# Reworked schedule for the last two query tiles: chunked probability transposes across two PSUM banks, attention ahead of the feed-forward, transposed hidden layer for both tiles, and a split gate step

A Trainium2 kernel in raw Bass, reviewed for correctness before it was run.

## The reference

~~~python
import numpy as np
import jax
import jax.numpy as jnp
def _softmax(x, axis=-1):
    return jax.nn.softmax(x, axis=axis)
def _gelu(x):
    return jax.nn.gelu(x, approximate=True)
def _silu(x):
    return jax.nn.silu(x)
def _sigmoid(x):
    return jax.nn.sigmoid(x)
def _layernorm(x, axis=-1, eps=1e-05):
    m = jnp.mean(x, axis=axis, keepdims=True)
    v = jnp.var(x, axis=axis, keepdims=True)
    return (x - m) / jnp.sqrt(v + eps)
def _scatter_add(tgt, idx, src, axis=0):
    return tgt.at[idx].add(src)
def _segment_sum(src, seg, n):
    return jax.ops.segment_sum(src, seg, n)
kernel_name = 'mk_xattn_ffn_d1_seqx_r4_524858'
def setup_inputs(seed: int=0):
    np.random.seed(seed)
    _w = jnp.asarray
    def _rec_inputs():
        import jax
        import jax.numpy as jnp
        _rk = jax.random.key(seed)
        x = -0.000125 + 0.9999 * jax.random.normal(jax.random.fold_in(_rk, 1), (2, 1024, 256), jnp.float32)
        _lenS = 1024 - jax.random.randint(jax.random.fold_in(_rk, 7), (2,), 0, max(1, 1024 // 4) + 1, jnp.int32)
        _lenS2 = 77 - jax.random.randint(jax.random.fold_in(_rk, 8), (2,), 0, max(1, 77 // 4) + 1, jnp.int32)
        _ctx_768P = jax.random.normal(jax.random.fold_in(_rk, 11), (2, 16, 192), jnp.float32)
        _ctx_768c = jax.random.dirichlet(jax.random.fold_in(_rk, 511), 0.3 * jnp.ones((16,), jnp.float32), (2, 77))
        _ctx_768t = jnp.einsum('bsk,bkd->bsd', _ctx_768c, _ctx_768P)
        _ctx_768t = _ctx_768t * jax.lax.rsqrt(jnp.mean(jnp.square(_ctx_768t)) + 1e-12) * 0.953939
        ctx_768 = -0.000191848 + 0.999787 * (_ctx_768t + 0.3 * jax.random.normal(jax.random.fold_in(_rk, 611), (2, 77, 192), jnp.float32))
        return (x, ctx_768)
    x, ctx_768 = _rec_inputs()
    def _L0_xattn_setup():
        import jax, jax.numpy as jnp
        import numpy as np
        NUM_HEADS = 8
        DIM_HEAD = 128
        SCALE = DIM_HEAD ** (-0.25)
        key = jax.random.key(seed)
        ks = jax.random.split(key, 7)
        B, Tq, Dq = (8, 1024, 256)
        Tk, Dc = (256, 192)
        inner = NUM_HEADS * DIM_HEAD
        s = lambda d: 1.0 / np.sqrt(d)
        return {'x': jax.random.normal(ks[0], (B, Tq, Dq), jnp.float32), 'context': jax.random.normal(ks[1], (B, Tk, Dc), jnp.float32), 'Wq': jax.random.normal(ks[2], (Dq, inner), jnp.float32) * s(Dq), 'Wk': jax.random.normal(ks[3], (Dc, inner), jnp.float32) * s(Dc), 'Wv': jax.random.normal(ks[4], (Dc, inner), jnp.float32) * s(Dc), 'Wo': jax.random.normal(ks[5], (inner, Dq), jnp.float32) * s(inner), 'bo': jnp.zeros((Dq,), jnp.float32)}
    _L0_xattn_all = _L0_xattn_setup()
    _L0_xattn_in = {k: v for k, v in _L0_xattn_all.items() if k in ('Wq', 'Wk', 'Wv', 'Wo', 'bo')}
    del _L0_xattn_all
    def _L0_ffn_setup():
        import jax, jax.numpy as jnp
        import numpy as np
        D_MODEL = 256
        EXPERT_DIM = 128
        N_EXPERTS = 8
        TOP_K = 2
        def _sq_relu(h):
            return jnp.square(jax.nn.relu(h))
        key = jax.random.key(seed)
        ks = jax.random.split(key, 6)
        s = 0.02
        x = jax.random.normal(ks[0], (2, 512, D_MODEL), dtype=jnp.float32)
        Ws1 = jax.random.normal(ks[1], (D_MODEL, EXPERT_DIM), dtype=jnp.float32) * s
        Ws2 = jax.random.normal(ks[2], (EXPERT_DIM, D_MODEL), dtype=jnp.float32) * s
        W1 = jax.random.normal(ks[3], (N_EXPERTS, D_MODEL, EXPERT_DIM), dtype=jnp.float32) * s
        W2 = jax.random.normal(ks[4], (N_EXPERTS, EXPERT_DIM, D_MODEL), dtype=jnp.float32) * s
        Wr = jax.random.normal(ks[5], (D_MODEL, N_EXPERTS), dtype=jnp.float32) * s
        return {'x': x, 'Ws1': Ws1, 'Ws2': Ws2, 'W1': W1, 'W2': W2, 'Wr': Wr}
    _L0_ffn_all = _L0_ffn_setup()
    _L0_ffn_in = {k: v for k, v in _L0_ffn_all.items() if k in ('Ws1', 'Ws2', 'W1', 'W2', 'Wr')}
    del _L0_ffn_all
    return {'x': x, 'ctx_768': ctx_768, 'L0_xattn_Wq': _L0_xattn_in['Wq'], 'L0_xattn_Wk': _L0_xattn_in['Wk'], 'L0_xattn_Wv': _L0_xattn_in['Wv'], 'L0_xattn_Wo': _L0_xattn_in['Wo'], 'L0_xattn_bo': _L0_xattn_in['bo'], 'L0_ffn_Ws1': _L0_ffn_in['Ws1'], 'L0_ffn_Ws2': _L0_ffn_in['Ws2'], 'L0_ffn_W1': _L0_ffn_in['W1'], 'L0_ffn_W2': _L0_ffn_in['W2'], 'L0_ffn_Wr': _L0_ffn_in['Wr']}
def reference(x, ctx_768, L0_xattn_Wq, L0_xattn_Wk, L0_xattn_Wv, L0_xattn_Wo, L0_xattn_bo, L0_ffn_Ws1, L0_ffn_Ws2, L0_ffn_W1, L0_ffn_W2, L0_ffn_Wr):
    import jax
    import jax.numpy as jnp
    def _L0_xattn_ref(x, context, Wq, Wk, Wv, Wo, bo):
        import jax, jax.numpy as jnp
        import numpy as np
        NUM_HEADS = 8
        DIM_HEAD = 128
        SCALE = DIM_HEAD ** (-0.25)
        B, Tq, _ = x.shape
        Tk = context.shape[1]
        h, C = (NUM_HEADS, DIM_HEAD)
        q = (x @ Wq).reshape(B, Tq, h, C) * SCALE
        k = (context @ Wk).reshape(B, Tk, h, C) * SCALE
        v = (context @ Wv).reshape(B, Tk, h, C)
        attn = jax.nn.softmax(jnp.einsum('bqhc,bkhc->bhqk', q, k), axis=-1)
        out = jnp.einsum('bhqk,bkhc->bqhc', attn, v).reshape(B, Tq, h * C)
        return out @ Wo + bo
    def _L0_ffn_ref(x, Ws1, Ws2, W1, W2, Wr):
        import jax, jax.numpy as jnp
        import numpy as np
        D_MODEL = 256
        EXPERT_DIM = 128
        N_EXPERTS = 8
        TOP_K = 2
        def _sq_relu(h):
            return jnp.square(jax.nn.relu(h))
        shape = x.shape
        xf = x.reshape(-1, D_MODEL)
        out_shared = _sq_relu(xf @ Ws1) @ Ws2
        logits = xf @ Wr
        top_vals, top_idx = jax.lax.top_k(logits, TOP_K)
        rw = jax.nn.softmax(top_vals.astype(jnp.float32), axis=-1).astype(x.dtype)
        onehot = jax.nn.one_hot(top_idx, N_EXPERTS, dtype=x.dtype)
        prob = jnp.einsum('tk,tke->te', rw, onehot)
        prob = jnp.trunc(prob)
        h = _sq_relu(jnp.einsum('td,edf->tef', xf, W1))
        y = jnp.einsum('tef,efd->ted', h, W2)
        out_routed = jnp.einsum('ted,te->td', y, prob)
        return (out_shared + out_routed).reshape(shape)
    x = x + _L0_xattn_ref(_layernorm(x, axis=-1), ctx_768, L0_xattn_Wq, L0_xattn_Wk, L0_xattn_Wv, L0_xattn_Wo, L0_xattn_bo)
    x = x + _L0_ffn_ref(_layernorm(x, axis=-1), L0_ffn_Ws1, L0_ffn_Ws2, L0_ffn_W1, L0_ffn_W2, L0_ffn_Wr)
    return x
_drawn_inputs = setup_inputs
def setup_inputs(seed=0):
    import zlib
    import numpy as np
    out = dict(_drawn_inputs(seed))
    spreads = {'L0_xattn_bo': (0.0, 0.1)}
    factors = {}
    for name, (base, spread) in spreads.items():
        noise = np.random.default_rng([zlib.crc32(name.encode()), seed]).standard_normal(out[name].shape)
        drawn = base * np.exp(spread * noise) if base else spread * noise
        out[name] = jnp.asarray(drawn.astype(out[name].dtype))
    for name, factor in factors.items():
        out[name] = (out[name] * factor).astype(out[name].dtype)
    return out
~~~

## The kernel before

This version passed the check below.

Parts that the change does not touch are left out, as marked.

~~~python
from contextlib import ExitStack
import concourse.bass as bass
from concourse import mybir
from concourse.alu_op_type import AluOpType as ALU
F32 = mybir.dt.float32
F32R = mybir.dt.float32r
I32 = mybir.dt.int32
ACT = mybir.ActivationFunctionType
X = mybir.AxisListType.X
P = 128
EPS = 1e-5
def live(t, tiles):
    return not isinstance(t, int) or 0 <= t < tiles
def program(nc, x, x_t, ctx_t, wq_t, wk, wv, wo, bo, ws1, ws2, w1, w2, wr, out):
    B, TQ, D = x.shape
    TK = ctx_t.shape[1] // B
    DC = ctx_t.shape[0]
    H = wk.shape[1] // P
    E, _, FE = w1.shape
    DCH = D // P
    CP = DC // 2
    BK = B * TK
    HK = H * TK
    HALF = H // 2 * TK
    KC = -(-HK // P)
    KLAST = HK - (KC - 1) * P
    TILES = B * TQ // P
    TG = TILES // 4
    NL = FE + E
    SCALE2 = float(P) ** -0.5
    assert B == 2 and FE == P and TILES % 4 == 0 and HALF <= 512 and KC == 5 and DCH == 2
    GATE_STEPS = 8
    WARM_UP = 10
    PB = (KC - 1) * P
    XO = P
    HO = XO + D
    assert PB == 512 and HO + P <= 512
    with ExitStack() as ctx:
        def sb(name, shape, dt=F32):
            return ctx.enter_context(nc.sbuf_tensor(name, shape, dt))
        def psum(name, shape):
            return ctx.enter_context(nc.psum_tensor(name, shape, F32))
        def sem(name):
            return ctx.enter_context(nc.semaphore(name))
# ... lines 45 to 53 left out
        a_lo = sb("a_lo", [P, DCH, B, HK], F32R)
        u_hi = sb("u_hi", [P, B, KC, D], F32R)
        u_lo = sb("u_lo", [P, B, KC, D], F32R)
        bo_sb = sb("bo_sb", [P, D])
# ... lines 58 to 151 left out
        xb_ready = sem("xb_ready")
        pt_done, g_done = sem("pt_done"), sem("g_done")
        pthi_ready, ptlo_ready = sem("pthi_ready"), sem("ptlo_ready")
        pthi_last, ptlo_last = sem("pthi_last"), sem("ptlo_last")
        g_ready = sem("g_ready")
        o_ready = sem("o_ready")
        x1_ready = sem("x1_ready")
        x1_kept = sem("x1_kept")
        bn2_done, mv2_done, var2_done, rvar2_done = (sem(n) for n in ("bn2_done", "mv2_done", "var2_done", "rvar2_done"))
        f_ready = sem("f_ready")
        last_ready = sem("last_ready")
        last_logits = sem("last_logits")
        relu_done, h2_ready = sem("relu_done"), sem("h2_ready")
        top_done, logits_done = sem("top_done"), sem("logits_done")
        gap_done = sem("gap_done")
        y_ready = sem("y_ready")
        gs = sem("gs")
        r_x, r_xt, r_xtc, r_h, r_hc, r_y, r_relu, r_acc, r_out, r_dve = (sem(n) for n in ("r_x", "r_xt", "r_xtc", "r_h", "r_hc", "r_y", "r_relu", "r_acc", "r_out", "r_dve"))
        def g_columns(t):
            return XO, (HO if isinstance(t, int) and t == 1 else HO + P)
        x_rows = x.rearrange("b (n p) d -> p n b d", p=P)
        out_rows = out.rearrange("b (n p) d -> p n b d", p=P)
        xt_rows = x_t.rearrange("(c p) (b n) -> p c b n", p=P, b=B)
        y_pairs = y_sb[:, :, :].rearrange("p (n b) d -> p n b d", b=B)
        x_pairs = x_sb[:, :, :].rearrange("p (n b) d -> p n b d", b=B)
        NB = TQ // P
        GB = NB // 4
        def pairs(eng, first, last, step):
            with eng.Fori(first // 2, last // 2) as j:
                for par in range(2):
                    step(2 * j + par, par)
        def wait_apart(eng, semaphore, count):
            eng.wait_ge(const_ready, 4)
# ... lines 185 to 187 left out
        def _(sp):
# ... lines 189 to 200 left out
            load_x(0)
            sp.dma_start(wsr_sb[:, :, 0:FE], ws1.rearrange("(c p) f -> p c f", p=P)).then_inc(wsr_in, 16)
            sp.dma_start(wsr_sb[:, :, FE:NL], wr.rearrange("(c p) e -> p c e", p=P)).then_inc(wsr_in, 16)
            sp.dma_start(wo_sb[:, :, :], wo.rearrange("(h p) d -> p h d", p=P)).then_inc(wo_in, 16)
            sp.dma_start(bo_sb[:, :], bo.rearrange("(a d) -> a d", a=1).broadcast_to([P, D])).then_inc(bo_in, 16)
            sp.dma_start(ws2_sb[:, :], ws2).then_inc(ws2_in, 16)
            for i in range(1, 4):
                load_x(i)
# ... lines 209 to 211 left out
            def store(k):
                sp.wait_ge(y_ready, 2 * k + 2)
                sp.dma_start(out_rows[:, k, :, :], y_sb[:, bass.ds(2 * k, 2), :]).then_inc(y_out, 16)
            keep_x1(0)
# ... lines 216 to 218 left out
            for b in range(B):
                sp.wait_ge(y_ready, 2 * (NB - 1) + b + 1)
                sp.dma_start(out_rows[:, NB - 1, b, :], y_sb[:, 2 * (NB - 1) + b, :]).then_inc(y_out, 16)
            sp.wait_ge(y_out, 16 * (NB + 1))
            sp.wait_ge(gs, GATE_STEPS)
            any_open = sp.value_load(flag[0:1, 0:1], min_val=0, max_val=1)
            with sp.If(any_open > 0):
# ... lines 226 to 233 left out
        def _(pe):
# ... lines 235 to 241 left out
            def make_a():
                for h in range(H):
# ... lines 244 to 252 left out
                    mm.then_inc(a_ready, 1)
            def u_chunk(b, c, to):
                rows = P if c < KC - 1 else KLAST
                heads = [h for h in range(H) if h * TK < c * P + rows and (h + 1) * TK > c * P]
# ... lines 257 to 265 left out
            def three(out_ap, hi, lo, rhs_hi, rhs_lo, first, last):
                pe.matmul(out_ap, hi, rhs_hi, start=first, stop=False)
                pe.matmul(out_ap, lo, rhs_hi, start=False, stop=False)
                return pe.matmul(out_ap, hi, rhs_lo, start=False, stop=last)
            def scores(t, par, parts=((0, 0), (0, 1), (1, 0), (1, 1))):
                if parts[0] == (0, 0):
                    pe.wait_ge(xt_ready, t + 1)
                    if not isinstance(t, int) or t >= 2:
                        pe.wait_ge(exp_done, 2 * t - 2)
                for half, c in parts:
                    if isinstance(t, int) and t == 0 and c == 0:
                        pe.wait_ge(alo_ready, (half + 1) * H // 2)
                    cols = slice(half * HALF, (half + 1) * HALF)
                    mm = three(s_ps[:, 2 * par + half, 0:HALF], xt_hi[:, par, c, :], xt_lo[:, par, c, :],
                               a_hi[:, c, par, cols], a_lo[:, c, par, cols], c == 0, c == DCH - 1)
                if parts[-1] == (1, 1):
                    mm.then_inc(s_ready, 1)
            def transposes(t, par):
                if live(t, TILES):
                    pe.wait_ge(probs_ready, 2 * t + 1)
                    for c in range(KC):
                        if (c + 1) * P > HALF and c * P <= HALF:
                            pe.wait_ge(probs_ready, 2 * t + 2)
                        to = g_ps[:, c * P:(c + 1) * P]
                        mm = pe.transpose(to, probs[:, par, c * P:(c + 1) * P], ident[:, :])
                        if c == KC - 2:
                            mm.then_inc(pt_done, 1)
                if live(t - 2, TILES):
                    pe.wait_ge(h2_ready, t - 1)
                    mm = pe.transpose(g_ps[:, PB + HO:PB + HO + P], h2[:, par, :], ident[:, :])
                return mm
            def transposes_x1(t, par, mm):
                if live(t - 1, TILES):
                    pe.wait_ge(x1_ready, t)
                    for c in range(DCH):
                        mm = pe.transpose(g_ps[:, PB + XO + c * P:PB + XO + (c + 1) * P],
                                          x1_tr[:, 1 - par, c * P:(c + 1) * P], ident[:, :])
                mm.then_inc(g_done, 1)
            def ffn(t, par):
                pe.wait_ge(g_ready, t)
                if not isinstance(t, int) or t >= 2:
                    pe.wait_ge(logits_done, t - 1)
                if not isinstance(t, int) or t >= 3:
                    pe.wait_ge(y_ready, t - 2)
                if live(t - 2, TILES):
                    pe.matmul(f_ps[:, 0:D], g_sb[:, D:D + P], ws2_sb[:, :], start=True, stop=True)
                for c in range(DCH):
                    mm = pe.matmul(f_ps[:, D:D + NL], g_sb[:, c * P:(c + 1) * P], wsr_c[:, c, :],
                                   start=c == 0, stop=c == DCH - 1)
                mm.then_inc(f_ready, 1)
            def attention(t, par):
                if isinstance(t, int) and t < 2:
                    pe.wait_ge(ulo_ready[t], 2)
                    if t == 0:
                        pe.wait_ge(ulo_ready[1], 2)
                        pe.wait_ge(ulastlo_ready, 1)
                pe.wait_ge(ptlo_ready, t + 1)
                for c in range(KC):
                    if c == KC - 1:
                        pe.wait_ge(ptlo_last, t + 1)
                    k = slice(0, P if c < KC - 1 else KLAST)
                    mm = three(o_ps[:, 0:D], pt_hi[k, c * P:(c + 1) * P], pt_lo[k, c * P:(c + 1) * P],
                               u_hi[k, par, c, :], u_lo[k, par, c, :], c == 0, c == KC - 1)
                mm.then_inc(o_ready, 1)
            def step(t, par):
                mm = transposes(t, par)
                if live(t + 2, TILES) and live(t - 1, TILES):
                    scores(t + 2, par, ((0, 0),))
                    transposes_x1(t, par, mm)
                    scores(t + 2, par, ((0, 1), (1, 0), (1, 1)))
                else:
                    transposes_x1(t, par, mm)
                    if live(t + 2, TILES):
                        scores(t + 2, par)
                if live(t - 1, TILES):
                    ffn(t, par)
                attention(t, par)
            pe.wait_ge(fill_ready, 1)
            for _ in range(WARM_UP):
                pe.matmul(f_ps[:, 0:P], mean_of[:, :], mean_of[:, :], start=True, stop=True)
            pe.wait_ge(ctx_in, 16)
            pe.wait_ge(wk_in, 16)
# ... lines 348 to 354 left out
            for c in range(DCH):
                mm = pe.matmul(f_ps[:, 0:NL], mean_of[:, :], wsr_sb[:, c, :], start=c == 0, stop=c == DCH - 1)
            mm.then_inc(wmean_ready, 1)
            pe.wait_ge(wo_in, 16)
            make_u(0, 0, once_banks[0])
            make_u(0, 1, once_banks[1])
            for b in range(B):
                mm = u_chunk(b, KC - 1, o_ps[:, b * D:(b + 1) * D])
            mm.then_inc(ulast_ready, 1)
            scores(1, 1)
            pe.wait_ge(wsr_ready, 1)
            make_u(1, 0, f_ps)
            pe.wait_ge(ulastlo_ready, 1)
            make_u(1, 1, o_ps)
            pe.wait_ge(const_ready, 4)
            pe.wait_ge(ulo_ready[0], 2)
            step(0, 0)
            pe.wait_ge(ws2_in, 16)
            step(1, 1)
            pairs(pe, 2, TILES - 2, step)
            for t in range(TILES - 2, TILES):
                step(t, t % 2)
            transposes_x1(TILES, 0, transposes(TILES, 0))
            pe.wait_ge(g_ready, TILES)
            pe.wait_ge(logits_done, TILES - 1)
            pe.wait_ge(y_ready, TILES - 2)
            for c in range(DCH):
                mm = pe.matmul(f_ps[:, D:D + P], wsr_c[:, c, 0:FE], g_sb[:, c * P:(c + 1) * P], start=c == 0, stop=c == DCH - 1)
            mm.then_inc(f_ready, 1)
            pe.matmul(s_ps[:, 0, 0:D], g_sb[:, D:D + P], ws2_sb[:, :], start=True, stop=True).then_inc(last_ready, 1)
            for c in range(DCH):
                mm = pe.matmul(s_ps[:, 1, 0:E], g_sb[:, c * P:(c + 1) * P], wsr_c[:, c, FE:NL], start=c == 0, stop=c == DCH - 1)
            mm.then_inc(last_logits, 1)
            pe.wait_ge(h2_ready, TILES)
            pe.matmul(s_ps[:, 2, 0:D], h2[:, 1, :], ws2_sb[:, :], start=True, stop=True).then_inc(last_ready, 1)
            pe.wait_ge(gs, GATE_STEPS - 2)
            pe.matmul(o_ps[0:1, 0:1], gate_any[:, 0:1], mean_of[:, 0:1], start=True, stop=True).then_inc(gs, 1)
            pe.wait_ge(gs, GATE_STEPS)
            any_open = pe.value_load(flag[0:1, 0:1], min_val=0, max_val=1)
            with pe.If(any_open > 0):
                pe.wait_ge(w12_in, 32)
                with pe.Fori(0, TILES) as t:
                    pe.wait_ge(r_x, t + 1)
                    for c in range(DCH):
                        mm = pe.transpose(g_ps[:, c * P:(c + 1) * P], xn[:, c * P:(c + 1) * P], ident[:, :])
                    mm.then_inc(r_xt, 1)
                    pe.wait_ge(r_xtc, t + 1)
                    for e in range(E):
                        for c in range(DCH):
                            mm = pe.matmul(s_ps[:, e // 4, (e % 4) * P:(e % 4 + 1) * P], w1_sb[:, e, c, :], xnt[:, c, :],
                                           start=c == 0, stop=c == DCH - 1)
                    mm.then_inc(r_h, 1)
                    pe.wait_ge(r_hc, t + 1)
                    for e in range(E):
                        mm = pe.matmul(routed_banks[e // 2][:, (e % 2) * D:(e % 2 + 1) * D], hr[:, e, :], w2_sb[:, e, :],
                                       start=True, stop=True)
                    mm.then_inc(r_y, 1)
        @block.scalar
        def _(act):
            def copy_transposes(t, par):
                if live(t, TILES):
                    act.wait_ge(pt_done, t + 1)
                    act.activation(pt_hi[:, 0:PB], g_ps[:, 0:PB], ACT.Copy).then_inc(pthi_ready, 1)
                act.wait_ge(g_done, t + 1)
                if live(t - 1, TILES):
                    lo, hi = g_columns(t)
                    act.activation(g_sb[:, lo - XO:hi - XO], g_ps[:, PB + lo:PB + hi], ACT.Copy).then_inc(g_ready, 1)
                if live(t, TILES):
                    act.activation(pt_hi[:, PB:PB + P], g_ps[:, PB:PB + P], ACT.Copy).then_inc(pthi_last, 1)
            def exps(t, par, half):
                if half == 0:
                    act.wait_ge(negmax_ready, t + 1)
                for h in range(half * H // 2, (half + 1) * H // 2):
                    e = act.activation(probs[:, par, h * TK:(h + 1) * TK],
                                       s_ps[:, 2 * par + half, (h - half * H // 2) * TK:(h - half * H // 2 + 1) * TK],
                                       ACT.Exp, bias=neg_max[:, par, h:h + 1], scale=rstd1[:, bass.ds(t, 1)],
                                       accum_out=sums[:, par, h:h + 1])
                e.then_inc(exp_done, 1)
            def relu(t, par):
                act.wait_ge(f_ready, t + 1)
                act.activation(h_relu[:, par, :], f_ps[:, D:D + FE], ACT.Relu).then_inc(relu_done, 1)
            def step(t, par):
                copy_transposes(t, par)
                if live(t + 1, TILES) and not (isinstance(t, int) and t == 0):
                    exps(t + 1, 1 - par, 1)
                if live(t - 1, TILES):
                    relu(t - 1, 1 - par)
                if live(t + 2, TILES):
                    exps(t + 2, par, 0)
            def hi_of_u(b, i, bank):
                act.wait_ge(u_ready[b], i + 1)
                act.activation(u_hi[:, b, 2 * i:2 * i + 2, :].rearrange("p c d -> p (c d)"), bank[:, :], ACT.Copy).then_inc(uhi_ready[b], 1)
            for g in range(H // 2):
                act.wait_ge(kt_ready, g + 1)
                act.activation(kt_sb[:, 2 * g:2 * g + 2, :].rearrange("p h n -> p (h n)"), s_ps[:, g, 0:2 * BK],
                               ACT.Copy, scale=SCALE2).then_inc(kt_copied, 1)
            act.wait_ge(fill_ready, 2)
            vt_heads = vt_sb[:, :, 0:H * (P + TK)].rearrange("p b (h n) -> p h b n", h=H)
            for g in range(H // 2):
                act.wait_ge(vt_ready, g + 1)
                for h in (2 * g, 2 * g + 1):
                    v = act.activation(vt_heads[:, h, :, P:P + TK],
                                       once_banks[g][:, (h % 2) * BK:(h % 2 + 1) * BK].rearrange("p (b n) -> p b n", b=B), ACT.Copy)
                v.then_inc(vt_copied, 1)
            for h in range(H):
                act.wait_ge(a_ready, h + 1)
                act.activation(a_hi[:, :, :, h * TK:(h + 1) * TK],
                               once_banks[h % 4][:, 0:DCH * BK].rearrange("p (c b k) -> p c b k", c=DCH, b=B),
                               ACT.Copy).then_inc(ahi_ready, 1)
            hi_of_u(0, 0, once_banks[0])
            exps(0, 0, 0)
            hi_of_u(0, 1, once_banks[1])
            act.wait_ge(ulast_ready, 1)
            act.activation(u_hi[0:KLAST, :, KC - 1, :], o_ps[0:KLAST, :].rearrange("p (b d) -> p b d", b=B),
                           ACT.Copy).then_inc(ulasthi_ready, 1)
            exps(0, 0, 1)
            exps(1, 1, 0)
            hi_of_u(1, 0, f_ps)
            exps(1, 1, 1)
            hi_of_u(1, 1, o_ps)
            step(0, 0)
            step(1, 1)
            pairs(act, 2, TILES - 2, step)
            for t in range(TILES - 2, TILES + 1):
                step(t, t % 2)
            act.wait_ge(gs, 2)
            act.activation(gap_e[:, :], gap_s[:, :], ACT.Exp).then_inc(gs, 1)
            act.wait_ge(gs, GATE_STEPS)
            any_open = act.value_load(flag[0:1, 0:1], min_val=0, max_val=1)
            with act.If(any_open > 0):
                with act.Fori(0, TILES) as t:
                    act.wait_ge(r_xt, t + 1)
                    act.activation(xnt, g_ps[:, 0:D].rearrange("p (c n) -> p c n", c=DCH), ACT.Copy).then_inc(r_xtc, 1)
                    act.wait_ge(r_h, t + 1)
                    for i in range(2):
                        a = act.activation(hr[:, 4 * i:4 * i + 4, :].rearrange("p e n -> p (e n)"), s_ps[:, i, :], ACT.Relu)
                    a.then_inc(r_relu, 1)
        @block.gpsimd
        def _(pool):
            def turned_x(t, par):
                if isinstance(t, int) and t % (2 * GB) == 0:
                    pool.wait_ge(xt_in[t // (2 * GB)], 32)
                if not isinstance(t, int) or t >= 2:
                    pool.wait_ge(s_ready, t - 1)
                src = xt_sb[:, :, par, bass.ds((t // 2) * P if isinstance(t, int) else block_col(t, par), P)]
                if isinstance(t, int) and t < 2:
                    pool.tensor_copy(xt_hi[:, par, :, :], src).then_inc(xthi_first, 1)
                    pool.wait_ge(xthi_first, t + 1)
                else:
                    pool.tensor_copy(xt_hi[:, par, :, :], src).then_inc(xthi_done, 1)
                    wait_apart(pool, xthi_done, t - 1)
                pool.tensor_tensor(xt_lo[:, par, :, :], src, xt_hi[:, par, :, :].bitcast(F32), ALU.subtract).then_inc(xt_ready, 1)
            def block_col(t, par):
                return (t - par) * (P // 2)
            def rstd_x(i):
                pool.wait_ge(var1_done, i + 1)
                at = slice(i * TG, (i + 1) * TG)
                pool.tensor_tensor(rstd1[:, at], var1[:, at], pow_neg[:, :], ALU.pow).then_inc(rstd1_done, 1)
            def normalise(t, par, half):
                pool.wait_ge(recip_ready, 2 * t + half + 1)
                rows = probs[:, par, half * HALF:(half + 1) * HALF].rearrange("p (h k) -> p h k", k=TK)
                hs = slice(half * H // 2, (half + 1) * H // 2)
                pool.tensor_tensor(rows, rows, recip[:, par, hs].unsqueeze(2).broadcast_to([P, H // 2, TK]),
                                   ALU.mult).then_inc(probs_ready, 1)
            def step(t, par):
                normalise(t, par, 0)
                if live(t + 2, TILES):
                    turned_x(t + 2, par)
                normalise(t, par, 1)
                pool.tensor_tensor(xb_sb[:, par, :], x_sb[:, t, :], bo_sb[:, :], ALU.add).then_inc(xb_ready, 1)
            pool.memset(ident[:, :], 0.0).then_inc(const_ready, 1)
            pool.memset(pow_neg[:, :], -0.5).then_inc(const_ready, 1)
            pool.memset(pow_pos[:, :], 0.5).then_inc(const_ready, 1)
            pool.wait_ge(const_ready, 3)
            pool.affine_select(out=ident[:, :], in_=ident[:, :], compare_op=ALU.not_equal, fill=1.0, base=0,
                               pattern=[[-1, P]], channel_multiplier=1).then_inc(const_ready, 1)
            turned_x(0, 0)
            turned_x(1, 1)
            rstd_x(0)
            rstd_x(1)
            pool.wait_ge(bo_in, 16)
            pool.wait_ge(x_in[0], 32)
            rstd_x(2)
            step(0, 0)
            rstd_x(3)
            for i in range(1, 4):
                pool.wait_ge(xt_in[i], 32)
                pool.wait_ge(x_in[i], 32)
            step(1, 1)
            pairs(pool, 2, TILES - 2, step)
            for t in range(TILES - 2, TILES):
                step(t, t % 2)
            pool.wait_ge(rvar2_done, TILES)
            pool.tensor_tensor(rstd2[:, :], rvar2[:, :], pow_pos[:, :], ALU.pow).then_inc(gs, 1)
        @block.vector
        def _(dve):
            def stats_x(i):
                tiles = range(i * TG, (i + 1) * TG)
                dve.wait_ge(x_in[i], 32)
                for t in tiles:
                    dve.bn_stats(bn1[:, t, :], x_sb[:, t, :]).then_inc(bn1_done, 1)
                for t in tiles:
                    dve.wait_ge(bn1_done, t + 1)
                    dve.bn_aggr(mv1[:, t, :], bn1[:, t, :]).then_inc(mv1_done, 1)
                dve.wait_ge(mv1_done, (i + 1) * TG)
                dve.tensor_scalar(var1[:, i * TG:(i + 1) * TG], mv1[:, i * TG:(i + 1) * TG, 1], EPS, None, ALU.add).then_inc(var1_done, 1)
            def stats_x1(t, par):
                dve.wait_ge(x1_ready, t + 1)
                dve.bn_stats(bn2[:, par, :], x1_tr[:, par, :]).then_inc(bn2_done, 1)
            def aggregate_x1(t, par):
                wait_apart(dve, bn2_done, t + 1)
                dve.bn_aggr(mv2[:, par, :], bn2[:, par, :]).then_inc(mv2_done, 1)
            def variance_x1(t, par):
                dve.wait_ge(mv2_done, t + 1)
                dve.tensor_scalar(var2[:, par:par + 1], mv2[:, par, 1:2], EPS, None, ALU.add).then_inc(var2_done, 1)
            def rvar_x1(t, par):
                dve.wait_ge(var2_done, t + 1)
                dve.reciprocal(rvar2[:, bass.ds(t, 1)], var2[:, par:par + 1]).then_inc(rvar2_done, 1)
            def maxima(t, par):
                dve.wait_ge(s_ready, t + 1)
                dve.tensor_reduce(row_max[:, par, :].rearrange("p (i h) -> p i h", i=2),
                                  s_ps[:, 2 * par:2 * par + 2, 0:HALF].rearrange("p i (h k) -> p i h k", k=TK),
                                  X, ALU.max).then_inc(max_done, 1)
            def neg_maxima(t, par):
                if isinstance(t, int) and t == 0:
                    dve.wait_ge(rstd1_done, 1)
                dve.wait_ge(max_done, t + 1)
                dve.tensor_scalar(neg_max[:, par, :], row_max[:, par, :], rstd1[:, bass.ds(t, 1)], -1.0,
                                  ALU.mult, ALU.mult).then_inc(negmax_ready, 1)
            def reciprocals(t, par, half):
                dve.wait_ge(exp_done, 2 * t + half + 1)
                hs = slice(half * H // 2, (half + 1) * H // 2)
                dve.reciprocal(recip[:, par, hs], sums[:, par, hs]).then_inc(recip_ready, 1)
            def lo_of_transposes(t, par):
                dve.wait_ge(pthi_ready, t + 1)
                dve.tensor_tensor(pt_lo[:, 0:PB], g_ps[:, 0:PB], pt_hi[:, 0:PB].bitcast(F32),
                                  ALU.subtract).then_inc(ptlo_ready, 1)
            def lo_of_last(t, par):
                dve.wait_ge(pthi_last, t + 1)
                dve.tensor_tensor(pt_lo[:, PB:PB + P], g_ps[:, PB:PB + P], pt_hi[:, PB:PB + P].bitcast(F32),
                                  ALU.subtract).then_inc(ptlo_last, 1)
            def attended(t, par):
                dve.wait_ge(o_ready, t + 1)
                dve.wait_ge(xb_ready, t + 1)
                if not isinstance(t, int) or t >= 2:
                    dve.wait_ge(x1_kept, 8 * (t - par))
                dve.tensor_tensor(x1_tr[:, par, :], o_ps[:, 0:D], xb_sb[:, par, :], ALU.add).then_inc(x1_ready, 1)
            def squares(t, par):
                dve.wait_ge(relu_done, t + 1)
                dve.tensor_tensor(h2[:, par, :], h_relu[:, par, :], h_relu[:, par, :], ALU.mult).then_inc(h2_ready, 1)
            def top_logits(t, par):
                if isinstance(t, int) and t == TILES - 1:
                    dve.wait_ge(last_logits, 1)
                    rows = s_ps[:, 1, 0:E]
                else:
                    wait_apart(dve, f_ready, t + 1)
                    rows = f_ps[:, D + FE:D + NL]
                dve.max(top8[:, par, :], rows).then_inc(top_done, 1)
                dve.tensor_copy(logits[:, t, :], rows).then_inc(logits_done, 1)
                dve.wait_ge(top_done, t + 1)
                dve.tensor_tensor(gap[:, bass.ds(t, 1)], top8[:, par, 1:2], top8[:, par, 0:1], ALU.subtract).then_inc(gap_done, 1)
            def result(t, par):
                if isinstance(t, int) and t >= TILES - 2:
                    dve.wait_ge(last_ready, t - TILES + 3)
                    rows = s_ps[:, 2 * par, 0:D]
                else:
                    dve.wait_ge(f_ready, t + 2)
                    rows = f_ps[:, 0:D]
                dve.wait_ge(rvar2_done, t + 1)
                dve.wait_ge(x1_kept, 8 * (t - par) + 16)
                dve.scalar_tensor_tensor(out=y_sb[:, t, :], in0=rows, scalar=rvar2[:, bass.ds(t, 1)],
                                         in1=x1_sb[:, t, :], op0=ALU.mult, op1=ALU.add).then_inc(y_ready, 1)
            def step(t, par):
                if live(t, TILES):
                    lo_of_transposes(t, par)
                if live(t - 1, TILES):
                    stats_x1(t - 1, 1 - par)
                if live(t, TILES):
                    lo_of_last(t, par)
                if live(t - 1, TILES):
                    aggregate_x1(t - 1, 1 - par)
                    variance_x1(t - 1, 1 - par)
                if live(t + 2, TILES):
                    maxima(t + 2, par)
                if live(t + 1, TILES) and not (isinstance(t, int) and t == 0):
                    reciprocals(t + 1, 1 - par, 1)
                if live(t + 2, TILES):
                    neg_maxima(t + 2, par)
# ... lines 643 to 652 left out
            def lo_of_u(b, i, bank):
                dve.wait_ge(uhi_ready[b], i + 1)
                at = (slice(None), b, slice(2 * i, 2 * i + 2), slice(None))
                dve.tensor_tensor(u_lo[at], bank[:, :].rearrange("p (c d) -> p c d", c=2), u_hi[at].bitcast(F32),
                                  ALU.subtract).then_inc(ulo_ready[b], 1)
            dve.memset(mean_of[:, :], 1.0 / D).then_inc(fill_ready, 1)
            dve.memset(vt_sb[:, :, :], 0.0).then_inc(fill_ready, 1)
            dve.memset(probs[:, :, HK:KC * P], 0.0).then_inc(fill_ready, 1)
            for i in range(2):
                hs = slice(i * H // 2, (i + 1) * H // 2)
                dve.wait_ge(wq_in[i], 16)
                dve.tensor_reduce(wq_mean[:, 0, hs], wqt_sb[:, hs, :], X, ALU.add).then_inc(wqs, 1)
                dve.wait_ge(wqs, 2 * i + 1)
                dve.tensor_scalar(wq_mean[:, 1, hs], wq_mean[:, 0, hs], 1.0 / D, None, ALU.mult).then_inc(wqs, 1)
                dve.wait_ge(wqs, 2 * i + 2)
                dve.tensor_tensor(wqt_sb[:, hs, :], wqt_sb[:, hs, :],
                                  wq_mean[:, 1, hs].unsqueeze(2).broadcast_to([P, H // 2, D]), ALU.subtract).then_inc(wq_ready, 1)
            stats_x(0)
            for h in range(H):
                dve.wait_ge(ahi_ready, h + 1)
                at = (slice(None), slice(None), slice(None), slice(h * TK, (h + 1) * TK))
                dve.tensor_tensor(a_lo[at], once_banks[h % 4][:, 0:DCH * BK].rearrange("p (c b k) -> p c b k", c=DCH, b=B),
                                  a_hi[at].bitcast(F32), ALU.subtract).then_inc(alo_ready, 1)
            maxima(0, 0)
            neg_maxima(0, 0)
            dve.wait_ge(wmean_ready, 1)
            dve.tensor_tensor(wsr_c[:, :, :], wsr_sb[:, :, :],
                              f_ps[:, 0:NL].unsqueeze(1).broadcast_to([P, DCH, NL]), ALU.subtract).then_inc(wsr_ready, 1)
            stats_x(1)
            lo_of_u(0, 0, once_banks[0])
            reciprocals(0, 0, 0)
            stats_x(2)
            lo_of_u(0, 1, once_banks[1])
            dve.wait_ge(ulasthi_ready, 1)
            dve.tensor_tensor(u_lo[0:KLAST, :, KC - 1, :], o_ps[0:KLAST, :].rearrange("p (b d) -> p b d", b=B),
                              u_hi[0:KLAST, :, KC - 1, :].bitcast(F32), ALU.subtract).then_inc(ulastlo_ready, 1)
            maxima(1, 1)
            neg_maxima(1, 1)
            reciprocals(0, 0, 1)
            stats_x(3)
            reciprocals(1, 1, 0)
            lo_of_u(1, 0, f_ps)
            reciprocals(1, 1, 1)
            lo_of_u(1, 1, o_ps)
            step(0, 0)
            dve.wait_ge(rstd1_done, 4)
            step(1, 1)
            pairs(dve, 2, TILES - 4, step)
            for t in range(TILES - 4, TILES):
                step(t, t % 2)
            stats_x1(TILES - 1, 1)
            aggregate_x1(TILES - 1, 1)
            variance_x1(TILES - 1, 1)
            rvar_x1(TILES - 1, 1)
            squares(TILES - 1, 1)
            result(TILES - 2, 0)
            result(TILES - 1, 1)
            top_logits(TILES - 1, 1)
            dve.wait_ge(gs, 1)
            dve.wait_ge(gap_done, TILES)
            dve.tensor_tensor(gap_s[:, :], gap[:, :], rstd2[:, :], ALU.mult).then_inc(gs, 1)
            dve.wait_ge(gs, 3)
            dve.tensor_scalar(gap_d[:, :], gap_e[:, :], 1.0, None, ALU.add).then_inc(gs, 1)
            dve.wait_ge(gs, 4)
            dve.tensor_scalar(gate[:, :], gap_d[:, :], 1.0, None, ALU.is_le).then_inc(gs, 1)
            dve.wait_ge(gs, 5)
            dve.tensor_reduce(gate_any[:, :], gate[:, :], X, ALU.max).then_inc(gs, 1)
            dve.wait_ge(gs, 7)
            dve.tensor_scalar(flag[:, :], o_ps[0:1, 0:1], 0.0, None, ALU.is_gt).then_inc(gs, 1)
            dve.wait_ge(gs, GATE_STEPS)
            any_open = dve.value_load(flag[0:1, 0:1], min_val=0, max_val=1)
            with dve.If(any_open > 0):
                with dve.Fori(0, TILES) as t:
                    dve.bn_stats(r_bn[:, :], x1_sb[:, t, :]).then_inc(r_dve, 1)
                    dve.tensor_reduce(gate_max[:, :], logits[:, t, :], X, ALU.max).then_inc(r_dve, 1)
                    dve.wait_ge(r_dve, 11 * t + 2)
                    dve.tensor_scalar(gate_e[:, :], logits[:, t, :], gate_max[:, 0:1], gate[:, bass.ds(t, 1)],
                                      ALU.is_equal, ALU.mult).then_inc(r_dve, 1)
                    dve.bn_aggr(r_mv[:, :], r_bn[:, :]).then_inc(r_dve, 1)
                    dve.wait_ge(r_dve, 11 * t + 4)
                    dve.tensor_scalar(xn, x1_sb[:, t, :], r_mv[:, 0:1], rstd2[:, bass.ds(t, 1)],
                                      ALU.subtract, ALU.mult).then_inc(r_x, 1)
                    dve.wait_ge(r_relu, t + 1)
                    dve.tensor_tensor(hr[:, :, :], hr[:, :, :], hr[:, :, :], ALU.mult).then_inc(r_hc, 1)
# ... lines 737 to 746 left out
def kernel(x, ctx_768, L0_xattn_Wq, L0_xattn_Wk, L0_xattn_Wv, L0_xattn_Wo, L0_xattn_bo,
# ... lines 748 to 763 left out
    ins = [nc.dram_tensor(name, a.shape, mybir.dt.from_np(a.dtype), kind="ExternalInput").ap() for name, a in arrays.items()]
    out = nc.dram_tensor("out", x.shape, mybir.dt.from_np(x.dtype), kind="ExternalOutput").ap()
# ... lines 766 to 769 left out
~~~

## The change

The change shortens the drain at the end of the token loop. For the last two tiles the transposed probabilities are copied and split in two halves held in different PSUM banks, so the copies overlap the remaining transposes. Attention then runs before the feed-forward work, with the last probability chunk copied ahead of the feed-forward operands. Both late tiles compute their hidden layer already transposed, with logits and output rows in score banks that have become free, and the `rstd2` power is taken in two pieces so that most of it is done early.

~~~diff
--- before.py
+++ after.py
@@ -28,9 +28,9 @@
     TG = TILES // 4
     NL = FE + E
     SCALE2 = float(P) ** -0.5
     assert B == 2 and FE == P and TILES % 4 == 0 and HALF <= 512 and KC == 5 and DCH == 2
-    GATE_STEPS = 8
+    GATE_STEPS = 9
     WARM_UP = 10
     PB = (KC - 1) * P
     XO = P
     HO = XO + D
@@ -167,9 +167,16 @@
         y_ready = sem("y_ready")
         gs = sem("gs")
         r_x, r_xt, r_xtc, r_h, r_hc, r_y, r_relu, r_acc, r_out, r_dve = (sem(n) for n in ("r_x", "r_xt", "r_xtc", "r_h", "r_hc", "r_y", "r_relu", "r_acc", "r_out", "r_dve"))
         def g_columns(t):
-            return XO, (HO if isinstance(t, int) and t == 1 else HO + P)
+            return XO, (HO if isinstance(t, int) and t in (1, TILES) else HO + P)
+        LAST = TILES - 2
+        def late(t):
+            return isinstance(t, int) and t >= LAST
+        def pt_bank(t, par, c):
+            return s_ps[:, 2 * par, (c - 2) * P:(c - 1) * P] if late(t) and c >= 2 else g_ps[:, c * P:(c + 1) * P]
+        def pt_count(t, pair):
+            return LAST + 2 * (t - LAST) + pair + 1 if late(t) else t + 1
         x_rows = x.rearrange("b (n p) d -> p n b d", p=P)
         out_rows = out.rearrange("b (n p) d -> p n b d", p=P)
         xt_rows = x_t.rearrange("(c p) (b n) -> p c b n", p=P, b=B)
         y_pairs = y_sb[:, :, :].rearrange("p (n b) d -> p n b d", b=B)
@@ -285,11 +292,11 @@
                     pe.wait_ge(probs_ready, 2 * t + 1)
                     for c in range(KC):
                         if (c + 1) * P > HALF and c * P <= HALF:
                             pe.wait_ge(probs_ready, 2 * t + 2)
-                        to = g_ps[:, c * P:(c + 1) * P]
+                        to = pt_bank(t, par, c) if c < KC - 1 else g_ps[:, PB:PB + P]
                         mm = pe.transpose(to, probs[:, par, c * P:(c + 1) * P], ident[:, :])
-                        if c == KC - 2:
+                        if c == KC - 2 or (late(t) and c == 1):
                             mm.then_inc(pt_done, 1)
                 if live(t - 2, TILES):
                     pe.wait_ge(h2_ready, t - 1)
                     mm = pe.transpose(g_ps[:, PB + HO:PB + HO + P], h2[:, par, :], ident[:, :])
@@ -318,10 +325,12 @@
                     pe.wait_ge(ulo_ready[t], 2)
                     if t == 0:
                         pe.wait_ge(ulo_ready[1], 2)
                         pe.wait_ge(ulastlo_ready, 1)
-                pe.wait_ge(ptlo_ready, t + 1)
+                pe.wait_ge(ptlo_ready, pt_count(t, 0))
                 for c in range(KC):
+                    if c == 2 and late(t):
+                        pe.wait_ge(ptlo_ready, pt_count(t, 1))
                     if c == KC - 1:
                         pe.wait_ge(ptlo_last, t + 1)
                     k = slice(0, P if c < KC - 1 else KLAST)
                     mm = three(o_ps[:, 0:D], pt_hi[k, c * P:(c + 1) * P], pt_lo[k, c * P:(c + 1) * P],
@@ -371,23 +380,39 @@
             step(0, 0)
             pe.wait_ge(ws2_in, 16)
             step(1, 1)
             pairs(pe, 2, TILES - 2, step)
-            for t in range(TILES - 2, TILES):
-                step(t, t % 2)
-            transposes_x1(TILES, 0, transposes(TILES, 0))
+            def turned_hidden(t):
+                for c in range(DCH):
+                    mm = pe.matmul(f_ps[:, D:D + P], wsr_c[:, c, 0:FE], g_sb[:, c * P:(c + 1) * P], start=c == 0, stop=c == DCH - 1)
+                mm.then_inc(f_ready, 1)
+            def late_logits(t):
+                for c in range(DCH):
+                    mm = pe.matmul(s_ps[:, 2 * (t % 2) + 1, 0:E], g_sb[:, c * P:(c + 1) * P], wsr_c[:, c, FE:NL],
+                                   start=c == 0, stop=c == DCH - 1)
+                mm.then_inc(last_logits, 1)
+            def late_rows(t):
+                pe.wait_ge(h2_ready, t + 1)
+                pe.matmul(s_ps[:, 2 * (t % 2), 0:D], h2[:, t % 2, :], ws2_sb[:, :], start=True, stop=True).then_inc(last_ready, 1)
+            transposes_x1(LAST, 0, transposes(LAST, 0))
+            attention(LAST, 0)
+            ffn(LAST, 0)
+            transposes_x1(LAST + 1, 1, transposes(LAST + 1, 1))
+            attention(LAST + 1, 1)
+            pe.wait_ge(g_ready, LAST + 1)
+            pe.wait_ge(logits_done, LAST)
+            pe.wait_ge(y_ready, LAST - 1)
+            pe.matmul(f_ps[:, 0:D], g_sb[:, D:D + P], ws2_sb[:, :], start=True, stop=True)
+            turned_hidden(LAST)
+            late_logits(LAST)
+            transposes_x1(TILES, 0, None)
             pe.wait_ge(g_ready, TILES)
-            pe.wait_ge(logits_done, TILES - 1)
-            pe.wait_ge(y_ready, TILES - 2)
-            for c in range(DCH):
-                mm = pe.matmul(f_ps[:, D:D + P], wsr_c[:, c, 0:FE], g_sb[:, c * P:(c + 1) * P], start=c == 0, stop=c == DCH - 1)
-            mm.then_inc(f_ready, 1)
-            pe.matmul(s_ps[:, 0, 0:D], g_sb[:, D:D + P], ws2_sb[:, :], start=True, stop=True).then_inc(last_ready, 1)
-            for c in range(DCH):
-                mm = pe.matmul(s_ps[:, 1, 0:E], g_sb[:, c * P:(c + 1) * P], wsr_c[:, c, FE:NL], start=c == 0, stop=c == DCH - 1)
-            mm.then_inc(last_logits, 1)
-            pe.wait_ge(h2_ready, TILES)
-            pe.matmul(s_ps[:, 2, 0:D], h2[:, 1, :], ws2_sb[:, :], start=True, stop=True).then_inc(last_ready, 1)
+            pe.wait_ge(relu_done, LAST + 1)
+            pe.wait_ge(y_ready, LAST)
+            turned_hidden(LAST + 1)
+            late_rows(LAST)
+            late_logits(LAST + 1)
+            late_rows(LAST + 1)
             pe.wait_ge(gs, GATE_STEPS - 2)
             pe.matmul(o_ps[0:1, 0:1], gate_any[:, 0:1], mean_of[:, 0:1], start=True, stop=True).then_inc(gs, 1)
             pe.wait_ge(gs, GATE_STEPS)
             any_open = pe.value_load(flag[0:1, 0:1], min_val=0, max_val=1)
@@ -411,17 +436,26 @@
                     mm.then_inc(r_y, 1)
         @block.scalar
         def _(act):
             def copy_transposes(t, par):
-                if live(t, TILES):
+                if late(t) and t < TILES:
+                    for pair in range(2):
+                        act.wait_ge(pt_done, pt_count(t, pair))
+                        act.activation(pt_hi[:, 2 * pair * P:2 * (pair + 1) * P], (g_ps[:, 0:2 * P], s_ps[:, 2 * par, 0:2 * P])[pair],
+                                       ACT.Copy).then_inc(pthi_ready, 1)
+                elif live(t, TILES):
                     act.wait_ge(pt_done, t + 1)
                     act.activation(pt_hi[:, 0:PB], g_ps[:, 0:PB], ACT.Copy).then_inc(pthi_ready, 1)
                 act.wait_ge(g_done, t + 1)
+                def copy_last():
+                    act.activation(pt_hi[:, PB:PB + P], g_ps[:, PB:PB + P], ACT.Copy).then_inc(pthi_last, 1)
+                if late(t) and t < TILES:
+                    copy_last()
                 if live(t - 1, TILES):
                     lo, hi = g_columns(t)
                     act.activation(g_sb[:, lo - XO:hi - XO], g_ps[:, PB + lo:PB + hi], ACT.Copy).then_inc(g_ready, 1)
-                if live(t, TILES):
-                    act.activation(pt_hi[:, PB:PB + P], g_ps[:, PB:PB + P], ACT.Copy).then_inc(pthi_last, 1)
+                if live(t, TILES) and not late(t):
+                    copy_last()
             def exps(t, par, half):
                 if half == 0:
                     act.wait_ge(negmax_ready, t + 1)
                 for h in range(half * H // 2, (half + 1) * H // 2):
@@ -476,9 +510,9 @@
             step(1, 1)
             pairs(act, 2, TILES - 2, step)
             for t in range(TILES - 2, TILES + 1):
                 step(t, t % 2)
-            act.wait_ge(gs, 2)
+            act.wait_ge(gs, 3)
             act.activation(gap_e[:, :], gap_s[:, :], ACT.Exp).then_inc(gs, 1)
             act.wait_ge(gs, GATE_STEPS)
             any_open = act.value_load(flag[0:1, 0:1], min_val=0, max_val=1)
             with act.If(any_open > 0):
@@ -543,10 +577,11 @@
             step(1, 1)
             pairs(pool, 2, TILES - 2, step)
             for t in range(TILES - 2, TILES):
                 step(t, t % 2)
-            pool.wait_ge(rvar2_done, TILES)
-            pool.tensor_tensor(rstd2[:, :], rvar2[:, :], pow_pos[:, :], ALU.pow).then_inc(gs, 1)
+            for tiles, done in ((slice(0, LAST), LAST), (slice(LAST, TILES), TILES)):
+                pool.wait_ge(rvar2_done, done)
+                pool.tensor_tensor(rstd2[:, tiles], rvar2[:, tiles], pow_pos[:, tiles], ALU.pow).then_inc(gs, 1)
         @block.vector
         def _(dve):
             def stats_x(i):
                 tiles = range(i * TG, (i + 1) * TG)
@@ -585,8 +620,15 @@
                 dve.wait_ge(exp_done, 2 * t + half + 1)
                 hs = slice(half * H // 2, (half + 1) * H // 2)
                 dve.reciprocal(recip[:, par, hs], sums[:, par, hs]).then_inc(recip_ready, 1)
             def lo_of_transposes(t, par):
+                if late(t):
+                    for pair in range(2):
+                        at = slice(2 * pair * P, 2 * (pair + 1) * P)
+                        dve.wait_ge(pthi_ready, pt_count(t, pair))
+                        dve.tensor_tensor(pt_lo[:, at], (g_ps[:, 0:2 * P], s_ps[:, 2 * par, 0:2 * P])[pair], pt_hi[:, at].bitcast(F32),
+                                          ALU.subtract).then_inc(ptlo_ready, 1)
+                    return
                 dve.wait_ge(pthi_ready, t + 1)
                 dve.tensor_tensor(pt_lo[:, 0:PB], g_ps[:, 0:PB], pt_hi[:, 0:PB].bitcast(F32),
                                   ALU.subtract).then_inc(ptlo_ready, 1)
             def lo_of_last(t, par):
@@ -602,21 +644,21 @@
             def squares(t, par):
                 dve.wait_ge(relu_done, t + 1)
                 dve.tensor_tensor(h2[:, par, :], h_relu[:, par, :], h_relu[:, par, :], ALU.mult).then_inc(h2_ready, 1)
             def top_logits(t, par):
-                if isinstance(t, int) and t == TILES - 1:
-                    dve.wait_ge(last_logits, 1)
-                    rows = s_ps[:, 1, 0:E]
+                if late(t):
+                    dve.wait_ge(last_logits, t - LAST + 1)
+                    rows = s_ps[:, 2 * par + 1, 0:E]
                 else:
                     wait_apart(dve, f_ready, t + 1)
                     rows = f_ps[:, D + FE:D + NL]
                 dve.max(top8[:, par, :], rows).then_inc(top_done, 1)
                 dve.tensor_copy(logits[:, t, :], rows).then_inc(logits_done, 1)
                 dve.wait_ge(top_done, t + 1)
                 dve.tensor_tensor(gap[:, bass.ds(t, 1)], top8[:, par, 1:2], top8[:, par, 0:1], ALU.subtract).then_inc(gap_done, 1)
             def result(t, par):
-                if isinstance(t, int) and t >= TILES - 2:
-                    dve.wait_ge(last_ready, t - TILES + 3)
+                if late(t):
+                    dve.wait_ge(last_ready, t - LAST + 1)
                     rows = s_ps[:, 2 * par, 0:D]
                 else:
                     dve.wait_ge(f_ready, t + 2)
                     rows = f_ps[:, 0:D]
@@ -697,28 +739,45 @@
             step(0, 0)
             dve.wait_ge(rstd1_done, 4)
             step(1, 1)
             pairs(dve, 2, TILES - 4, step)
-            for t in range(TILES - 4, TILES):
+            for t in range(TILES - 4, LAST):
                 step(t, t % 2)
+            for t in (LAST, LAST + 1):
+                par = t % 2
+                lo_of_transposes(t, par)
+                lo_of_last(t, par)
+                stats_x1(t - 1, 1 - par)
+                aggregate_x1(t - 1, 1 - par)
+                variance_x1(t - 1, 1 - par)
+                rvar_x1(t - 1, 1 - par)
+                if t == LAST:
+                    reciprocals(t + 1, 1 - par, 1)
+                attended(t, par)
+                squares(t - 1, 1 - par)
+                if t == LAST:
+                    top_logits(t - 1, 1 - par)
+                result(t - 2, par)
+                if t > LAST:
+                    top_logits(t - 1, 1 - par)
             stats_x1(TILES - 1, 1)
             aggregate_x1(TILES - 1, 1)
             variance_x1(TILES - 1, 1)
             rvar_x1(TILES - 1, 1)
             squares(TILES - 1, 1)
             result(TILES - 2, 0)
             result(TILES - 1, 1)
             top_logits(TILES - 1, 1)
-            dve.wait_ge(gs, 1)
+            dve.wait_ge(gs, 2)
             dve.wait_ge(gap_done, TILES)
             dve.tensor_tensor(gap_s[:, :], gap[:, :], rstd2[:, :], ALU.mult).then_inc(gs, 1)
-            dve.wait_ge(gs, 3)
+            dve.wait_ge(gs, 4)
             dve.tensor_scalar(gap_d[:, :], gap_e[:, :], 1.0, None, ALU.add).then_inc(gs, 1)
-            dve.wait_ge(gs, 4)
+            dve.wait_ge(gs, 5)
             dve.tensor_scalar(gate[:, :], gap_d[:, :], 1.0, None, ALU.is_le).then_inc(gs, 1)
-            dve.wait_ge(gs, 5)
+            dve.wait_ge(gs, 6)
             dve.tensor_reduce(gate_any[:, :], gate[:, :], X, ALU.max).then_inc(gs, 1)
-            dve.wait_ge(gs, 7)
+            dve.wait_ge(gs, 8)
             dve.tensor_scalar(flag[:, :], o_ps[0:1, 0:1], 0.0, None, ALU.is_gt).then_inc(gs, 1)
             dve.wait_ge(gs, GATE_STEPS)
             any_open = dve.value_load(flag[0:1, 0:1], min_val=0, max_val=1)
             with dve.If(any_open > 0):
~~~

## The check

The check is the build for the chip, then a run in the instruction-level simulator with its race detector on. The run must end, and the outputs must be finite and agree with the reference within bounds. The ways it can end:

A. it passes
B. a data race: two accesses to the same memory (SBUF, PSUM or DRAM) that nothing orders, a PSUM bank conflict among them
C. a semaphore race: a wait that different increments can meet, or an increment or clear that is not ordered with a wait and can change what the wait sees
D. deadlock or hang: instructions wait on each other for ever, whether the build finds the cycle, the simulator stops, or the run times out
E. NaN or inf turns up in an output or on the way
F. wrong values: finite, but they differ from the reference by more than the check allows
G. a read of memory that was never written or still holds another tile's data, or an access out of bounds
H. the build refuses the kernel: no space, an operand or instruction that the hardware rules do not allow, or a check of the builder such as low-precision accumulation
I. the chip stops the program with an error

## The review, before the run

Sizes: `TILES`=16, `LAST`=14, `HALF`=308, `KC`=5, `KLAST`=104. `g_ps` bank 0 holds chunks 0–3. Bank 1 holds chunk 4 (columns 512–639), x1 (640–895) and h2 (896–1023).

**Semaphore counts**
- `pt_done`, `pthi_ready` and `ptlo_ready` each stand at 14 after tile 13. Tile 14 brings 15 and 16, tile 15 brings 17 and 18. `pt_count` gives exactly these numbers.
- `f_ready`: 13 from the loop, 14 from `ffn(LAST, 0)`, 15 and 16 from `turned_hidden`. `relu` of tiles 13, 14 and 15 waits for 14, 15 and 16.
- `g_done` reaches 17 and `g_ready` 16. `g_columns(16)` stops at `HO`, since no h2 was transposed for that step.
- `last_logits` and `last_ready` go 1, 2, in the order DVE waits for them.
- `gs`: Pool 1–2, gap 3, exp 4, add 5, gate 6, max 7, PE 8, flag 9. All waits moved with `GATE_STEPS = 9`.

**Deadlock**
- `attention(14)` needs `pthi_last` 15, which follows `g_done` 15, issued earlier on PE.
- `transposes(15)` needs `probs_ready` 32. `reciprocals(15, 1, 1)` is kept before `attended(14)`, and its exps come before `relu(13)` on ACT.
- `turned_hidden(14)` needs `logits_done` 14 and `y_ready` 13, both produced in DVE's trip 14.
- `turned_hidden(15)` needs `y_ready` 14, and `result(13)` waits for `f_ready` 15. No cycle found.

**Reuse of score banks**
- Chunks 2–3 of tile 14 overwrite `s_ps` bank 0 after `probs_ready` 30, hence after its exps. Tile 15 does the same in bank 2 after 32.
- `late_rows` writes banks 0 and 2 after `attention` has waited for `ptlo_ready` 16 and 18, so ACT and DVE have finished reading there.
- Logits go to banks 1 and 3, whose exps are done.

**`f_ps`**
- PE waits for `logits_done`, `y_ready` and the explicit `relu_done` 15 before overwriting.
- DVE runs `squares` before `top_logits` and `result` in its late trips, so its reads follow ACT's relu.

**SBUF**
- `pt_hi` is rewritten only after a `pt_done` that follows the preceding attention on PE.
- `g_sb` is rewritten after a `g_done` that follows its matmuls.
- `x1_tr`, `h2`, `h_relu` and `recip` keep their old chains.
- Pool reads `rvar2[:, 0:14]` after 14 increments, while DVE writes other columns.

**Shapes and numerics**
- `h2` of a late tile is [FE, tokens] and serves directly as the stationary operand. The arithmetic is otherwise unchanged, and every transposed column read has been written.

**Least trusted place: `g_ps` bank 1 in `copy_transposes` for tiles 14 and 15**
- The old code copied the feed-forward columns first and chunk 4 second. `pthi_last` therefore also meant that ACT had left the bank.
- Now `copy_last()` raises `pthi_last` first, and ACT then runs `act.activation(g_sb[:, lo - XO:hi - XO], g_ps[:, PB + lo:PB + hi], ACT.Copy)`, 384 columns of the same bank.
- DVE's `lo_of_last` waits only with `dve.wait_ge(pthi_last, t + 1)` and reads `g_ps[:, PB:PB + P]`. Nothing orders it against the `g_sb` copy, and `g_ready` is waited for only by PE.
- Both start off the same completion, so they overlap on all four quadrants, once at tile 14 and once at tile 15.
- The columns are disjoint (512–639 against 640–1023) and both are reads, so byte-level race rules allow it.
- The Trainium skill's PSUM page says ScalarE and VectorE may not be in one bank and quadrant at the same time, reads against reads included.
- Every other use of a bank by two engines in the visible code is serialised. The doubt left is whether the detector applies the rule to two reads.

Chances: A 0.39, B 0.50, C 0.02, D 0.03, E 0.01, F 0.02, G 0.01, H 0.01, I 0.01.

Forecast: B

## The result

The version failed with a data race.

~~~text
PsumBankConflict: PSUM bank conflict (core 0): DVE READ(g_ps) and the earlier Activation READ(g_ps) both use PSUM bank 5, partitions 0-31, and nothing orders them: the earlier instruction is Activation instruction #207 and engine DVE is only synchronized with Activation instructions through #206. Two engines may not access one 2048-byte PSUM bank within the same 32-partition quadrant at the same time, reads included and whether or not their bytes overlap (here partitions 0-127 on Activation and 0-127 on DVE): the bank is one single-ported RAM per partition and the hardware does not arbitrate. On trn2 the NEFF runs to completion and NRT reports TRAINIUM_NC_ERROR_TYPE_PSUM_COLLISION (NRT_EXEC_COMPLETED_WITH_ERR, code 1004), a colliding read can return corrupted data and a colliding Activation or DVE write is mostly dropped; measured for every pairing of a PE write, an Activation read or write and a DVE read or write in one block, clean across quadrants and across banks. Order the two with a semaphore wait, or put them on different banks. (neuron-cc's scheduler fences such pairs, in a pass concourse does not run; Tile serializes the accesses to each PSUM bank.)
Prior Instruction I-837 : ACT Activation out=[dt.float32@g_sb_set:[[384, 128], [1, 384]]] in=[dt.float32@g_ps_set+640:[[1024, 128], [1, 384]], 0, 1, 0] func=ActivationFunctionType.Copy  update:S[g_ready]++1
Current Instruction I-1433 : DVE TensorTensor wait:S[pthi_last]>=15 out=[dt.float32r@pt_lo_set+512:[[640, 128], [1, 128]]] in=[dt.float32@g_ps_set+512:[[1024, 128], [1, 128]], dt.float32@pt_hi_set+512:[[640, 128], [1, 128]]] op=AluOpType.subtract  update:S[ptlo_last]++1
~~~

## The repair

A later version passed the same check. Against the failing version:

~~~diff
--- before.py
+++ after.py
@@ -440,27 +440,23 @@
                 if late(t) and t < TILES:
                     for pair in range(2):
                         act.wait_ge(pt_done, pt_count(t, pair))
                         act.activation(pt_hi[:, 2 * pair * P:2 * (pair + 1) * P], (g_ps[:, 0:2 * P], s_ps[:, 2 * par, 0:2 * P])[pair],
                                        ACT.Copy).then_inc(pthi_ready, 1)
                 elif live(t, TILES):
                     act.wait_ge(pt_done, t + 1)
                     act.activation(pt_hi[:, 0:PB], g_ps[:, 0:PB], ACT.Copy).then_inc(pthi_ready, 1)
                 act.wait_ge(g_done, t + 1)
-                def copy_last():
-                    act.activation(pt_hi[:, PB:PB + P], g_ps[:, PB:PB + P], ACT.Copy).then_inc(pthi_last, 1)
-                if late(t) and t < TILES:
-                    copy_last()
                 if live(t - 1, TILES):
                     lo, hi = g_columns(t)
                     act.activation(g_sb[:, lo - XO:hi - XO], g_ps[:, PB + lo:PB + hi], ACT.Copy).then_inc(g_ready, 1)
-                if live(t, TILES) and not late(t):
-                    copy_last()
+                if live(t, TILES):
+                    act.activation(pt_hi[:, PB:PB + P], g_ps[:, PB:PB + P], ACT.Copy).then_inc(pthi_last, 1)
             def exps(t, par, half):
                 if half == 0:
                     act.wait_ge(negmax_ready, t + 1)
                 for h in range(half * H // 2, (half + 1) * H // 2):
                     e = act.activation(probs[:, par, h * TK:(h + 1) * TK],
                                        s_ps[:, 2 * par + half, (h - half * H // 2) * TK:(h - half * H // 2 + 1) * TK],
                                        ACT.Exp, bias=neg_max[:, par, h:h + 1], scale=rstd1[:, bass.ds(t, 1)],
                                        accum_out=sums[:, par, h:h + 1])
                 e.then_inc(exp_done, 1)
~~~

## Which parts matter

Each of these was run through the same check:

- only the part of the repair at lines 456 to 457 (from `if live(t, TILES) and not late(t):`) of the failing version: failed with a data race ("RaceCondition: Single-core race (core 0) / WRITE(pt_hi) without proper synchronization with prior op WRITE(pt_hi) which is Activation instruction #206, but this WRITE is only synchronized with Activation instructions through #199. / Prior Instruction I-836 : ACT Activation wait:S[g_done]>=15 out=[dt.float32r@pt_hi_set+512:[[640, 128], [1, 128]]] in=[dt.float32@g_ps_set+512:[[1024, 128], [1, 128]], 0, 1, 0] func=ActivationFunctionType.Copy  update:S[pthi_last]++1")

## Why

**The fault.** It lies in `copy_transposes` on ACT, in the branch for the late tiles:

- `if late(t) and t < TILES:` now calls `copy_last()` directly after `act.wait_ge(g_done, t + 1)`. That copies chunk 4 from `g_ps[:, PB:PB + P]` and raises `pthi_last`.
- ACT then issues `act.activation(g_sb[:, lo - XO:hi - XO], g_ps[:, PB + lo:PB + hi], ACT.Copy)`, which raises only `g_ready`.

With `PB` = 512 and `XO` = 128, chunk 4 is columns 512–639. For tile 14 the second copy reads columns 640–1023, which is the message's `g_ps_set+640` with 384 columns. In fp32, column 512 is byte 2048, so both ranges fill one 2048-byte bank, which the tool calls bank 5.

**The order of events at tile 14.**

1. PE raises `g_done` to 15 after the x1 transposes.
2. ACT runs the chunk-4 copy and raises `pthi_last` to 15. This is I-836, instruction #206.
3. ACT issues the `g_sb` copy, I-837, instruction #207.
4. DVE's `lo_of_last` waits with `dve.wait_ge(pthi_last, t + 1)`, that is 15, and reads `g_ps[:, PB:PB + P]`.

The wait in step 4 is met by #206, so DVE is "only synchronized with Activation instructions through #206". In the shown code the one semaphore that #207 raises is `g_ready`, which PE waits for and DVE does not. Each tile raises `pthi_last` once, so the message's `S[pthi_last]>=15` is tile 14.

The columns are disjoint and both accesses are reads. The conflict rests on the bank and the 32-partition quadrant alone.

**What the old order provided.** The version before copied the `g_sb` columns first and chunk 4 second. `pthi_last` was then carried by ACT's last read of that bank for the tile, so DVE's single wait covered both ACT reads. Moving the chunk-4 copy forward left every count unchanged but took away what the increment stood for.

**What the repair does.** It puts the old order back. The definition of `copy_last` and its early call go, and the copy runs after the `g_sb` copy under `if live(t, TILES):` with no exception for late tiles. `pthi_last` again comes from the later ACT instruction, so DVE starts after both reads. This is a cure: the accesses are now ordered. The price is that chunk 4 again waits behind the `g_sb` copy.

Both edits belong together. Changing only lines 456 to 457 leaves the early call in place, so chunk 4 would be copied twice per late tile. That run failed with a write-write race on `pt_hi` against I-836. By the code, the later write is the second chunk-4 copy of the same tile, the one after the `g_sb` copy, although the tool text printed does not show it. Removing only the early call was not run. It would leave tile 14 without a chunk-4 copy, and `pthi_last` would never reach 15.

The rest of the change survives in the passing version and is not the cause: the halves in `pt_bank`, `pt_count`, the split `rstd2`, the late logits and rows, and the new `gs` counts. Wrapping the copy in a helper is harmless in itself.

**Not settled.** Tile 15 has the same code order, so the same conflict is expected there, but the report names only the one pair. Keeping the early copy and giving DVE a wait on `g_ready` before `lo_of_last` was not run.

## On a chip

Yes, whenever the two reads overlap in time: the Trainium skill's PSUM page reports that ScalarE and VectorE reads of one bank and quadrant raise `PSUM_COLLISION` (status 1004) even at disjoint columns, and that the colliding reads mostly return wrong data. That could corrupt `g_sb` or `pt_lo`. Nothing shown measures whether these two instructions would actually overlap on silicon.

## The review in hindsight

The review was right on the letter, the place and the mechanism. The deciding step was asking what `pthi_last` had meant before the reorder: "`pthi_last` therefore also meant that ACT had left the bank." From there it checked that DVE waits for nothing else, and that both column ranges lie in one bank. The tool's message names exactly this pair.

Two small flaws remain. "Both start off the same completion" is loose. DVE starts on the completion of the chunk-4 copy, but ACT's `g_sb` copy waits for nothing after `act.wait_ge(g_done, t + 1)` and simply comes next in ACT's order. The missing ordering is the same either way.

The review also left 0.39 on passing because it doubted that the detector treats two reads as a conflict. The check's own wording counts a PSUM bank conflict as a race, and the PSUM rule that the review cited includes reads, so that doubt was too large.

## What to carry to other kernels

When instructions on one engine are reordered, ask of each semaphore which earlier instructions its increment also covered for a waiter on another engine. A count that still matches can now be raised one instruction too early. For PSUM, ask this per 2048-byte bank and 32-partition quadrant: two engines' reads need ordering even when their columns are disjoint. Check that the increment the other engine waits for covers the last access the first engine makes to the bank before the other may enter, and that the first engine's next access to the bank waits for the other in turn.
